# A change to a kernel

A Trainium2 kernel in raw Bass. Each change is traced through the code before it is run; then its result is given, and at the end why.

## The inputs

From the reference program:

~~~python
kernel_name = 'mk_adj_ffn_d1_adj_r2_8a59fe'
~~~

The reference program's inputs, by name, type and shape:

~~~text
x: float32 [8, 2048, 128]
adj: float32 [2048, 2048]
L0_gnn_W: float32 [128, 128]
L0_ffn_router_w: float32 [8, 128]
L0_ffn_w1: float32 [8, 128, 128]
L0_ffn_b1: float32 [8, 128]
L0_ffn_w2: float32 [8, 128, 128]
L0_ffn_b2: float32 [8, 128]
~~~

## The kernel

This version passes the check below. Parts that the changes do not touch are left out, as marked.

~~~python
import concourse.bass as bass
from concourse import mybir
from contextlib import ExitStack
FP32 = mybir.dt.float32
FP32R = mybir.dt.float32r
U32 = mybir.dt.uint32
ALU = mybir.AluOpType
ACT = mybir.ActivationFunctionType
AX = mybir.AxisListType
P = 128
class Plan:
    pass
def gnn_moe_kernel(nc, x, adj, gnn_w, router_w, w1, b1, w2, b2, out):
    B, N, D = x.shape
    E = router_w.shape[0]
    MB = N // P
    CW = 512
    NC = N // CW
    Q = CW // P
    U = NC * B
    PAIRS = B // 2
    v = Plan()
    v.x, v.adj, v.gnn_w, v.router_w, v.w1, v.b1, v.w2, v.b2, v.out = x, adj, gnn_w, router_w, w1, b1, w2, b2, out
    v.B, v.N, v.D, v.E, v.MB, v.CW, v.NC, v.Q, v.U, v.PAIRS = B, N, D, E, MB, CW, NC, Q, U, PAIRS
    v.EPS = 1e-5
    assert D == P and N % CW == 0 and B % 2 == 0 and E == 8 and PAIRS == NC
    v.s_dram = nc.dram_tensor("s_scratch", (NC, P, MB, CW), FP32, kind="Internal").ap()
    v.xn_dram = nc.dram_tensor("xn_scratch", (B, P, MB, D), FP32, kind="Internal").ap()
    v.z_dram = nc.dram_tensor("z_scratch", (U, P, 2, CW), FP32, kind="Internal").ap()
    v.c_dram = nc.dram_tensor("c_scratch", (U, 2 * E, CW), FP32, kind="Internal").ap()
    v.res_dram = nc.dram_tensor("res_scratch", (U, P, CW), FP32, kind="Internal").ap()
    ctx = ExitStack()
    with ctx:
        limit = nc.sbuf_usable_end
        cursor = [nc.sbuf_base]
        def sb(name, shape, dt, at=None):
            c = cursor if at is None else at
            size = 4
            for n in shape[1:]:
                size *= n
            c[0] = (c[0] + 63) // 64 * 64
            t = nc.alloc_sbuf_tensor_at(name, shape, dt, offset=c[0])
            c[0] += size
            return t
        def sem(name):
            return ctx.enter_context(nc.semaphore(name))
# ... lines 47 to 54 left out
        v.d_row = sb("d_row", [P, N], FP32)
        v.d_col = sb("d_col", [P, 2 * MB], FP32)
        base = cursor[0]
        at = [base]
        v.l_hi, v.l_lo, region = [None] * 2, [None] * 2, []
        for i in range(2):
            region.append(at[0])
            v.l_hi[i] = sb(f"l_hi{i}", [P, MB, CW], FP32R, at)
            region.append(at[0])
            v.l_lo[i] = sb(f"l_lo{i}", [P, MB, CW], FP32R, at)
        region.append(at[0])
        v.s_st = sb("s_st", [P, Q, CW], FP32, at)
        v.xn_in = [sb(f"xn_in{i}", [P, MB // 2, P], FP32, at) for i in range(2)]
        v.x_hi = [sb(f"x_hi{i}", [P, MB // 2, P], FP32R, at) for i in range(4)]
        v.x_lo = [sb(f"x_lo{i}", [P, MB // 2, P], FP32R, at) for i in range(4)]
# ... lines 70 to 91 left out
        v.sum_top = sb("sum_top", [P, Q], FP32, at)
        v.guarded = sb("guarded", [P, Q], FP32, at)
        v.inv_top = sb("inv_top", [P, Q], FP32, at)
        v.gate = sb("gate", [P, Q, E], FP32, at)
        v.gate_hl = sb("gate_hl", [P, Q, 2 * E], FP32, at)
        v.gate_t = sb("gate_t", [2 * E, CW], FP32, at)
        v.x_stats = sb("x_stats", [P, MB, 6], FP32, at)
        v.x_mv = sb("x_mv", [P, MB, 2], FP32, at)
        v.x_var = sb("x_var", [P, MB], FP32, at)
        v.x_rstd = sb("x_rstd", [P, MB], FP32, at)
        v.x_shift = sb("x_shift", [P, MB], FP32, at)
        assert at[0] <= limit, at
        at = [region[0]]
# ... lines 105 to 116 stand in the diff
        v.deg_parts = sb("deg_parts", [P, 2, MB], FP32, at)
        v.deg = sb("deg", [P, MB], FP32, at)
        v.deg_pos = sb("deg_pos", [P, MB], FP32, at)
        v.deg_safe = sb("deg_safe", [P, MB], FP32, at)
        v.deg_root = sb("deg_root", [P, MB], FP32, at)
        v.d_inv = sb("d_inv", [P, MB], FP32, at)
        v.diag_d = sb("diag_d", [P, Q, P], FP32, at)
        assert at[0] <= region[4] + Q * CW * 4, at
        at = [base]
        v.w_raw = sb("w_raw", [P, 2, E, P], FP32, at)
        v.b2_raw = sb("b2_raw", [P, P], FP32, at)
        v.pick_raw = sb("pick_raw", [P, E, P], FP32, at)
        v.w1_hi = sb("w1_hi", [P, E, P], FP32R, at)
# ... lines 130 to 139 left out
        R = v.R = 4
# ... lines 141 to 146 left out
        assert at[0] <= limit, at
# ... lines 148 to 158 left out
            def _(pe):
                setup.tensor(pe)
                graph.tensor(pe)
            @block.scalar
            def _(act):
                setup.scalar(act)
                graph.scalar(act)
            @block.vector
            def _(dve):
                setup.vector(dve)
                graph.vector(dve)
        build_experts(nc, sem, v)
def ln_program(nc, sem, v):
# ... lines 172 to 190 stand in the diff
        last.then_inc(ln.mv_done, 1)
        dve.wait_ge(ln.mv_done, n + 1)
        dve.tensor_scalar(v.x_var[:, ms[0]:ms[-1] + 1], v.x_mv[:, ms[0]:ms[-1] + 1, 1], EPS, None,
                          ALU.add).then_inc(ln.var_done, 1)
    def root(pool, b, half):
        part = slice(half * HB, (half + 1) * HB)
        pool.wait_ge(ln.var_done, 2 * b + half + 1)
        pool.tensor_tensor(out=v.x_rstd[:, part], in0=v.x_var[:, part], in1=v.neg_half[:, part],
                           op=ALU.pow).then_inc(ln.rstd_done, 1)
    def shift(dve, b, half):
        part = slice(half * HB, (half + 1) * HB)
        dve.wait_ge(ln.rstd_done, 2 * b + half + 1)
# ... lines 203 to 221 stand in the diff
    B, N, D, E, MB, CW, NC, Q = v.B, v.N, v.D, v.E, v.MB, v.CW, v.NC, v.Q
    low, up, s_low, s_up, s0 = v.low, v.up, v.s_low, v.s_up, v.s0
    ident, ones = v.ident, v.ones
    ln = v.ln = ln_program(nc, sem, v)
    low_in = [sem(f"low_in{i}") for i in range(3)]
    up_in = [sem(f"up_in{i}") for i in range(3)]
    consts_made = v.consts_made = sem("consts_made")
    turned = sem("turned")
    summed = sem("summed")
    relued = sem("relued")
    deg_added = sem("deg_added")
    low_out = [sem(f"low_out{i}") for i in range(2)]
    up_out = [sem(f"up_out{i}") for i in range(2)]
    deg_ready = v.deg_ready = sem("deg_ready")
    safe_step = sem("safe_step")
    root_ready = sem("root_ready")
    diag_ready = sem("diag_ready")
    d_spread = sem("d_spread")
    d_row_ready = v.d_row_ready = sem("d_row_ready")
    small_in = v.small_in = sem("small_in")
    v.small_loads = 3
    def groups(k):
        out = [("low", k, g, Q * g, min(Q, k + 1 - Q * g)) for g in range(k // Q + 1)]
        out += [("up", k, g, Q * g, min(Q, k - Q * g)) for g in range((k + Q - 1) // Q)]
        return out
# ... lines 247 to 253 stand in the diff
    def stores_before(k, up_to=None):
        same = [kk for kk in range(k % 2, k, 2)]
        return 16 * sum(len(low_stores(kk)) for kk in same), 16 * sum(kk >= Q for kk in same)
    v.s_stores = [(low_out[i], stores_before(MB + i)[0]) for i in range(2)]
    v.s_stores += [(up_out[i], stores_before(MB + i)[1]) for i in range(2)]
    def sync(sp):
        for k in range(MB):
            s = k % 3
            if k >= 3:
                sp.wait_ge(summed, last_of_step[k - 3])
            sp.dma_start(low[s][:, 0:(k + 1) * P], v.adj[k * P:(k + 1) * P, 0:(k + 1) * P]).then_inc(low_in[s], 16)
# ... lines 265 to 275 stand in the diff
        pool.memset(v.neg_half[:, :], -0.5).then_inc(consts_made, 1)
        for e in range(E):
            pool.memset(v.iota_e[:, :, e:e + 1], float(e)).then_inc(consts_made, 1)
# ... lines 279 to 286 stand in the diff
    def scalar(act):
        act.dma_start(v.gnn_w_sb[:, :], v.gnn_w).then_inc(small_in, 16)
        with nc.allow_non_contiguous_dma(reason="small transposed constants"):
            act.dma_start(v.rwt_sb[:, :], v.router_w.rearrange("e d -> d e")).then_inc(small_in, 16)
            act.dma_start(v.b1_sb[:, :], v.b1.rearrange("e h -> h e")).then_inc(small_in, 16)
        for n, (kind, k, g, j0, nj) in enumerate(every):
            act.wait_ge(summed, n + 1)
            owed_low, owed_up = stores_before(k)
            if kind == "low" and g == 1:
                wait(act, low_out[k % 2], owed_low)
            if kind == "up" and g == 0 and k >= Q:
                wait(act, up_out[k % 2], owed_up)
                act.wait_ge(deg_added, k - 2)
            src = v.total[n % 4][:, 0:nj * P]
            if kind == "low":
                dst = s0[:, k, 0:nj * P] if g == 0 else s_low[k % 2][:, j0 * P - CW:(j0 + nj) * P - CW]
                act.activation(dst, src, ACT.Relu, accum_out=v.deg_low[:, k, g:g + 1]).then_inc(relued, 1)
            else:
                dst = s0[:, j0:j0 + nj, k * P:(k + 1) * P] if k < Q else s_up[k % 2][:, j0:j0 + nj, :]
                act.activation(dst, src.rearrange("p (a f) -> p a f", f=P), ACT.Relu).then_inc(relued, 1)
            if n + 1 == last_of_step[k] and k >= Q:
                act.wait_ge(relued, n + 1)
                for c0, c1 in low_stores(k):
                    end = min((k + 1) * P, c1 * CW)
                    if c1 * CW <= (k + 1) * P:
                        act.dma_start(v.s_dram[c0:c1, :, k, :].rearrange("c p n -> p c n"),
                                      s_low[k % 2][:, c0 * CW - CW:end - CW].rearrange("p (c n) -> p c n", c=c1 - c0)
                                      ).then_inc(low_out[k % 2], 16)
                    else:
                        act.dma_start(v.s_dram[c0, :, k, 0:end - c0 * CW],
# ... lines 317 to 325 stand in the diff
    def tensor(pe):
        pe.wait_ge(consts_made, 4 + E)
        for n, (kind, k, g, j0, nj) in enumerate(every):
            s = k % 3
            if (kind, g) == ("low", 0):
                pe.wait_ge(low_in[s], 16 * (k // 3 + 1))
                if k:
                    pe.wait_ge(up_in[s], 16 * len([kk for kk in range(1, k + 1) if kk % 3 == s]))
            if n >= LNB:
                pe.wait_ge(summed, n - LNB + 1)
            bank = v.banks[n % LNB]
            for i in range(nj):
                j = j0 + i
                src = up[s][:, j, :] if kind == "low" and j < k else low[s][:, j * P:(j + 1) * P]
                last = pe.transpose(bank[:, i * P:(i + 1) * P], src, ident[:, :])
            last.then_inc(turned, 1)
# ... lines 342 to 347 left out
    def vector(dve):
        dve.memset(v.deg_low[:, :, :], 0.0).then_inc(deg_ready, 1)
        dve.memset(v.deg_up[:, :, :], 0.0).then_inc(deg_ready, 1)
        dve.wait_ge(deg_ready, 2)
        for n, (kind, k, g, j0, nj) in enumerate(every):
            s = k % 3
            dve.wait_ge(turned, n + 1)
            if n >= 4:
                dve.wait_ge(relued, n - 3)
            src = (low[s][:, j0 * P:(j0 + nj) * P] if kind == "low"
                   else up[s][:, j0:j0 + nj, :].rearrange("p a f -> p (a f)"))
            dve.tensor_tensor(out=v.total[n % 4][:, 0:nj * P], in0=v.banks[n % LNB][:, 0:nj * P], in1=src,
                              op=ALU.add).then_inc(summed, 1)
            if kind == "up" and j0 + nj == k:
# ... lines 362 to 372 stand in the diff
        dve.tensor_reduce(out=v.deg_parts[:, 1, :], in_=v.deg_up[:, :, :].rearrange("p k j -> p j k"),
                          axis=AX.X, op=ALU.add).then_inc(deg_ready, 1)
        dve.wait_ge(deg_ready, 3)
        dve.tensor_tensor(out=v.deg[:, :], in0=v.deg_parts[:, 0, :], in1=v.deg_parts[:, 1, :], op=ALU.add).then_inc(deg_ready, 1)
        dve.wait_ge(deg_ready, 4)
        dve.tensor_scalar(v.deg_pos[:, :], v.deg[:, :], 0.0, None, ALU.is_gt).then_inc(deg_ready, 1)
        dve.wait_ge(deg_ready, 5)
        dve.tensor_scalar(v.deg_parts[:, 0, :], v.deg_pos[:, :], -1.0, 1.0, ALU.mult, ALU.add).then_inc(safe_step, 1)
        dve.wait_ge(safe_step, 1)
        dve.scalar_tensor_tensor(out=v.deg_safe[:, :], in0=v.deg[:, :], scalar=0.5, in1=v.deg_parts[:, 0, :],
                                 op0=ALU.mult, op1=ALU.add).then_inc(deg_ready, 1)
        dve.wait_ge(root_ready, 1)
        dve.tensor_tensor(out=v.d_inv[:, :], in0=v.deg_root[:, :], in1=v.deg_pos[:, :], op=ALU.mult).then_inc(deg_ready, 1)
        dve.wait_ge(deg_ready, 7)
        for half in range(2):
# ... lines 388 to 392 left out
                              in1=v.d_inv[:, c * Q:(c + 1) * Q][:, :, None].to_broadcast([P, Q, P]),
                              op=ALU.mult).then_inc(diag_ready, 1)
    stage = Plan()
    stage.sync, stage.gpsimd, stage.tensor, stage.scalar, stage.vector = sync, gpsimd, tensor, scalar, vector
    return stage
def wait(eng, semaphore, n):
    if not isinstance(n, int) or n > 0:
        eng.wait_ge(semaphore, n)
def graph_stage(nc, sem, v):
    B, E, MB, CW, NC, Q, U, PAIRS = v.B, v.E, v.MB, v.CW, v.NC, v.Q, v.U, v.PAIRS
    ident = v.ident
    HB = MB // 2
# ... lines 405 to 412 stand in the diff
    l_made = sem("l_made")
    l_hi_done = sem("l_hi_done")
    l_lo_done = sem("l_lo_done")
    l_lo_early = sem("l_lo_early")
    acc_copied = sem("acc_copied")
    w_done = sem("w_done")
    x_res_in = sem("x_res_in")
    x1_done = sem("x1_done")
    mv_done = sem("mv_done")
    var_done = sem("var_done")
    rstd_done = sem("rstd_done")
    z_done = sem("z_done")
# ... lines 425 to 429 left out
    logits_done = sem("logits_done")
    logits_copied = sem("logits_copied")
    idx_done = sem("idx_done")
    shift_done = sem("shift_done")
    exp_done = sem("exp_done")
    route_step = sem("route_step")
    gate_done = sem("gate_done")
    gate_turned = sem("gate_turned")
    gate_copied = sem("gate_copied")
    res_stored = sem("res_stored")
    z_stored = sem("z_stored")
    gate_stored = sem("gate_stored")
# ... lines 442 to 447 stand in the diff
        for c in range(NC):
            for s in range(2):
                body(c, 0, s, B * c + s, False)
            end = PAIRS - (c in (0, NC - 1))
            with eng.Fori(1, end) as p:
                for s in range(2):
                    body(c, p, s, 2 * p + (B * c + s), False)
            if end < PAIRS:
                for s in range(2):
                    u = B * (c + 1) - 2 + s
                    body(c, PAIRS - 1, s, u, u == U - 1)
    def sync(sp):
        def load_s(c, r):
            first = (r + c) % NC * Q
            sp.wait_ge(l_lo_done, lows_before(c, r))
            sp.dma_start(v.s_st[:, :, :], v.s_dram[c][:, first:first + Q, :]).then_inc(s_loaded, 16)
        def load_x(c, b, u, half):
            wait(sp, x_lo_done, 2 * u + half - 1)
            for i in range(2):
                g = (c + 2 * half + i) % NC
                sp.dma_start(v.xn_in[half][:, i * Q:(i + 1) * Q, :],
                             v.xn_dram[b, :, g * Q:(g + 1) * Q, :]
# ... lines 470 to 481 stand in the diff
                for half in range(2):
                    load_x((u + 1) // B, (u + 1) % B, u + 1, half)
            wait(sp, x1_done, u)
            sp.dma_start(v.x_res[:, :, :],
                         v.x[b, c * CW:(c + 1) * CW, :].rearrange("(q p) f -> p q f", p=P)
                         ).then_inc(x_res_in, 16)
            if b % 2 == 0 and c + 1 < NC:
                if u == 0:
                    sp.wait_ge(l_lo_early, 2)
# ... lines 491 to 499 stand in the diff
                r = half * HB + i
                xh, xl = v.x_hi[2 * s + half][:, i, :], v.x_lo[2 * s + half][:, i, :]
                lh, ll = v.l_hi[c % 2][:, r, :], v.l_lo[c % 2][:, r, :]
                pe.matmul(acc[s][:, :], xh, lh, start=(r == 0), stop=False)
                pe.matmul(acc[s][:, :], xh, ll, start=False, stop=False)
                last = pe.matmul(acc[s][:, :], xl, lh, start=False, stop=(r == MB - 1))
            if blocks[-1] == HB - 1:
                last.then_inc(half_used, 1)
        def project(u):
            pe.wait_ge(acc_copied, u + 1)
            wait(pe, x1_done, u)
            for q in range(Q):
                last = pe.matmul(ps_w[:, q * P:(q + 1) * P], v.y_t[:, q * P:(q + 1) * P], v.gnn_w_sb[:, :],
                                 start=True, stop=True)
            last.then_inc(w_done, 1)
        def turn_z(u):
            pe.wait_ge(z_done, u + 1)
            for q in range(Q):
                last = pe.transpose(ps_z[:, q * P:(q + 1) * P], v.z[:, q, :], ident[:, :])
            last.then_inc(zt_done, 1)
        def route(u):
            pe.wait_ge(z_t_done, u + 1)
            wait(pe, logits_copied, u)
            for q in range(Q):
                last = pe.matmul(ps_r[:, q * E:(q + 1) * E], v.z_t[:, q * P:(q + 1) * P], v.rwt_sb[:, :],
                                 start=True, stop=True)
            last.then_inc(logits_done, 1)
        def turn_gate(u):
            pe.wait_ge(gate_done, u + 1)
            wait(pe, gate_copied, u)
            for q in range(Q):
                last = pe.transpose(ps_c[0:2 * E, q * P:(q + 1) * P], v.gate_hl[:, q, :], ident[:, :])
            last.then_inc(gate_turned, 1)
        def body(c, p, s, u, last):
            known = isinstance(u, int)
            if known and u == 0:
                pe.wait_ge(l_lo_early, 1)
                pe.wait_ge(v.small_in, 16 * v.small_loads)
            elif known and s == 0 and p == 0:
                pe.wait_ge(l_lo_done, lows_before(c + 1, 0))
            pe.wait_ge(x_lo_done, 2 * u + 1)
            wait(pe, acc_copied, u - 1)
            propagate(c, s, u, 0, range(0, Q))
            if not (known and u < 1):
                project(u - 1)
            if known and u == 0:
                pe.wait_ge(l_lo_done, 1)
            propagate(c, s, u, 0, range(Q, HB))
            if not (known and u < 2):
                turn_gate(u - 2)
            pe.wait_ge(x_lo_done, 2 * u + 2)
            if known and u == 0:
                pe.wait_ge(l_lo_early, 2)
            propagate(c, s, u, 1, range(0, Q))
            if not (known and u < 1):
                turn_z(u - 1)
            if known and u == 0:
                pe.wait_ge(l_lo_done, 2)
            propagate(c, s, u, 1, range(Q, HB))
            if not (known and u < 1):
                route(u - 1)
        over_units(pe, body)
        turn_gate(U - 2)
        project(U - 1)
        turn_z(U - 1)
        route(U - 1)
        turn_gate(U - 1)
    def scalar(act):
        def l_high(c, r):
            act.wait_ge(l_made, NC * c + r + 1)
            if c >= 2:
                act.wait_ge(half_used, 2 * B * (c - 1))
            src = v.s_st[:, :, :] if c else v.s0[:, r * Q:(r + 1) * Q, :]
            act.activation(v.l_hi[c % 2][:, bass.ds(r * Q, Q), :], src, ACT.Copy).then_inc(l_hi_done, 1)
        def x_high(u, half, s, chunk):
            if chunk:
                act.wait_ge(xn_loaded[half], 32 * u + (32 - 32 * B))
# ... lines 577 to 583 stand in the diff
            act.activation(v.y_t[:, :], acc[s][:, :], ACT.Copy).then_inc(acc_copied, 1)
        def copy_z(u):
            act.wait_ge(zt_done, u + 1)
            wait(act, logits_done, u)
            wait(act, z_lo_done, u)
            act.activation(v.z_t[:, :], ps_z[:, :], ACT.Copy).then_inc(z_t_done, 1)
            wait(act, z_stored, 16 * u)
            act.wait_ge(z_t_done, u + 1)
            act.activation(v.z_hl[:, 0, :], v.z_t[:, :], ACT.Copy).then_inc(z_hi_done, 1)
        def copy_gate(u):
            act.wait_ge(gate_turned, u + 1)
            wait(act, gate_stored, 16 * u)
            act.activation(v.gate_t[:, :], ps_c[0:2 * E, :], ACT.Copy).then_inc(gate_copied, 1)
            act.wait_ge(gate_copied, u + 1)
            act.dma_start(v.c_dram[bass.ds(u, 1)].rearrange("a e n -> (a e) n"), v.gate_t[:, :]).then_inc(gate_stored, 16)
        def store_z(u):
            act.wait_ge(res_done, u + 1)
            act.dma_start(v.res_dram[bass.ds(u, 1)].rearrange("a p n -> (a p) n"),
                          v.res[:, :, :].rearrange("p q f -> p (q f)")).then_inc(res_stored, 16)
            act.wait_ge(z_hi_done, u + 1)
            act.wait_ge(z_lo_done, u + 1)
            act.dma_start(v.z_dram[bass.ds(u, 1)].rearrange("a p h n -> (a p) h n"),
                          v.z_hl[:, :, :].bitcast(FP32)).then_inc(z_stored, 16)
# ... lines 607 to 638 stand in the diff
        copy_z(U - 1)
        store_z(U - 1)
        exps(U - 1)
        copy_gate(U - 1)
        act.wait_ge(gate_stored, 16 * U)
        act.wait_ge(res_stored, 16 * U)
        act.wait_ge(z_stored, 16 * U)
    def gpsimd(pool):
        def l_low(c, r):
            pool.wait_ge(l_hi_done, NC * c + r + 1)
            src = v.s_st[:, :, :] if c else v.s0[:, r * Q:(r + 1) * Q, :]
# ... lines 650 to 687 stand in the diff
        def make_l(c, r):
            if c:
                dve.wait_ge(s_loaded, 16 * (NC * (c - 1) + r + 1))
            group = v.s_st if c else v.s0[:, r * Q:(r + 1) * Q, :]
            for j in range(Q):
                last = dve.scalar_tensor_tensor(
                    out=group[:, j, :], in0=group[:, j, :], scalar=v.d_col[:, bass.ds((r + c) * Q + j, 1)],
                    in1=v.d_row[:, c * CW:(c + 1) * CW], op0=ALU.mult, op1=ALU.mult)
            if isinstance(r, int) and r == 0:
                last.then_inc(l_scaled, 1)
                dve.wait_ge(l_scaled, c + 1)
                for j in range(Q):
                    part = group[:, j, j * P:(j + 1) * P]
                    last = dve.tensor_tensor(out=part, in0=part, in1=ident[:, :], op=ALU.add)
            last.then_inc(l_made, 1)
        def l_low_early(r):
            dve.wait_ge(l_hi_done, r + 1)
            dve.tensor_tensor(out=v.l_lo[0][:, r * Q:(r + 1) * Q, :], in0=v.s0[:, r * Q:(r + 1) * Q, :],
                              in1=v.l_hi[0][:, r * Q:(r + 1) * Q, :].bitcast(FP32), op=ALU.subtract).then_inc(l_lo_early, 1)
        def mid(u):
            dve.wait_ge(w_done, u + 1)
            dve.wait_ge(x_res_in, 16 * u + 16)
            wait(dve, res_done, u)
# ... lines 711 to 714 left out
            for q in range(Q):
                last = dve.bn_stats(out=v.stats[:, q, :], in_=v.x1[:, q, :])
            dve.drain()
            for q in range(Q):
                last = dve.bn_aggr(out=v.mv[:, q, :], in_=v.stats[:, q, :])
            last.then_inc(mv_done, 1)
# ... lines 721 to 723 left out
            wait(dve, zt_done, u)
            for q in range(Q):
                last = dve.tensor_scalar(v.z[:, q, :], v.x1[:, q, :], v.mv[:, q, 0:1], v.rstd[:, q:q + 1],
                                         ALU.subtract, ALU.mult)
            last.then_inc(z_done, 1)
            dve.wait_ge(z_done, u + 1)
            wait(dve, res_stored, 16 * u)
            dve.tensor_tensor(out=v.res[:, :, :], in0=v.x1[:, :, :], in1=v.z[:, :, :], op=ALU.add).then_inc(res_done, 1)
        def z_low(u):
            dve.wait_ge(z_hi_done, u + 1)
            dve.tensor_tensor(out=v.z_hl[:, 1, :], in0=v.z_t[:, :], in1=v.z_hl[:, 0, :].bitcast(FP32),
                              op=ALU.subtract).then_inc(z_lo_done, 1)
        def gates_first(u):
# ... lines 737 to 743 left out
            for q in range(Q):
                last = dve.max_index(out=v.top_idx[:, q, :], in_max=v.top_val[:, q, :], in_values=logits[:, q, :])
            last.then_inc(idx_done, 1)
            wait(dve, exp_done, u)
            dve.tensor_tensor(out=v.shifted[:, :, :], in0=logits[:, :, :], in1=v.top_val[:, :, 0:1].to_broadcast([P, Q, E]),
                              op=ALU.subtract).then_inc(shift_done, 1)
        def gates_second(u):
# ... lines 751 to 777 left out
            wait(dve, gate_turned, u)
            dve.tensor_copy(v.gate_hl[:, :, 0:E].bitcast(FP32R), v.gate[:, :, :]).then_inc(gate_step, 1)
            dve.wait_ge(gate_step, 2 * u + 2)
            dve.tensor_tensor(out=v.gate_hl[:, :, E:2 * E].bitcast(FP32R), in0=v.gate[:, :, :],
                              in1=v.gate_hl[:, :, 0:E], op=ALU.subtract).then_inc(gate_done, 1)
        dve.wait_ge(v.deg_ready, 9)
        dve.wait_ge(v.d_row_ready, 1)
        make_l(0, 0)
        make_l(0, 1)
        l_low_early(0)
        make_l(0, 2)
        make_l(0, 3)
        l_low_early(2)
# ... lines 791 to 812 stand in the diff
        gates_second(U - 2)
        mid(U - 1)
        z_low(U - 1)
        gates_first(U - 1)
        gates_second(U - 1)
    stage = Plan()
    stage.sync, stage.gpsimd, stage.tensor, stage.scalar, stage.vector = sync, gpsimd, tensor, scalar, vector
    return stage
def build_experts(nc, sem, v):
    B, E, CW, NC, Q, U, PAIRS, R = v.B, v.E, v.CW, v.NC, v.Q, v.U, v.PAIRS, v.R
    T = E * U
    ps_h = [v.banks[0], v.banks[1]]
    ps_g = [v.banks[2], v.banks[3]]
# ... lines 826 to 847 left out
    stored = [sem(f"stored{i}") for i in range(2)]
    def over_units(eng, body):
        for s in range(2):
            body(0, s, s)
        with eng.Fori(1, U // 2) as h:
            for s in range(2):
                body(h, s, 2 * h + s)
    with nc.Block() as block:
        @block.sync
        def _(sp):
# ... lines 858 to 863 left out
            def body(h, s, u):
                if not isinstance(u, int):
                    u = sp.snap(u)
                wait(sp, h_done, E * (u - 1) if isinstance(u, int) else E * u - E)
                sp.dma_start(v.z_e[s][:, :, :].bitcast(FP32),
                             v.z_dram[bass.ds(u, 1)].rearrange("a p h n -> (a p) h n")).then_inc(z_in[s], 16)
                wait(sp, o_done, E * (u - 1) - E + 1 if isinstance(u, int) else E * u - 2 * E + 1)
                wait(sp, g_done, E * (u - 1) if isinstance(u, int) else E * u - E)
                sp.dma_start(v.c_e[s][0:2 * E, :].bitcast(FP32),
                             v.c_dram[bass.ds(u, 1)].rearrange("a e n -> (a e) n")).then_inc(c_in[s], 16)
                wait(sp, fin_done, u - 1)
# ... lines 875 to 878 left out
        def _(pool):
# ... lines 880 to 887 left out
            def store(h, s, u):
                pool.wait_ge(fin_done, u + 1)
                if isinstance(u, int):
                    b, n = u % B, u // B * CW
                else:
                    b, n = u & (B - 1), (u // B) * CW
                rows = v.out[bass.ds(b, 1)][:, bass.ds(n, CW), :]
                pool.dma_start(rows.rearrange("a (q p) f -> p (a q) f", p=P),
                               v.fin[s][:, :].rearrange("p (q f) -> p q f", f=P)).then_inc(stored[s], 16)
            over_units(pool, store)
            for s in range(2):
                pool.wait_ge(stored[s], 16 * (U // 2))
        @block.tensor
        def _(pe):
            def up_product(s, u, e):
# ... lines 903 to 907 left out
                wait(pe, gelu_done, t - 1)
# ... lines 909 to 911 left out
                wait(pe, gated_done, t - 1)
                pe.matmul(ps_g[k][:, :], v.pick[:, e, :], v.c_e[s][:, :], start=True, stop=True).then_inc(g_done, 1)
            def down_product(s, u, e):
                t = E * u + e
                if e == 0:
                    wait(pe, ot_copied, u - 1)
# ... lines 918 to 924 left out
            def turn_out(u):
                pe.wait_ge(ot_copied, u + 1)
                wait(pe, fin_done, u)
                for q in range(Q):
                    last = pe.transpose(ps_t[:, q * P:(q + 1) * P], v.o_t[:, q * P:(q + 1) * P], v.ident[:, :])
                last.then_inc(o_turned, 1)
            pe.wait_ge(w_hi_made, 4)
            pe.wait_ge(w_lo_made, 3)
            def body(h, s, u):
                known = isinstance(u, int)
                for e in range(E):
# ... lines 936 to 938 left out
                    elif not (known and u == 0):
                        down_product(1 - s, u - 1, E + e - LAG)
                    if e == 4 and not (known and u == 0):
                        turn_out(u - 1)
            over_units(pe, body)
            for e in range(E - LAG, E):
                down_product(1, U - 1, e)
            turn_out(U - 1)
        @block.scalar
        def _(act):
            for i, half in enumerate((v.w1_hi, v.w2_hi)):
                act.wait_ge(weights_in[i], 16)
                act.activation(half[:, :, :], v.w_raw[:, i, :, :], ACT.Copy).then_inc(w_hi_made, 1)
            act.wait_ge(b2_in, 32)
            act.activation(v.b2_hi[:, :], v.b2_raw[:, :], ACT.Copy).then_inc(w_hi_made, 1)
            act.wait_ge(consts_made, 5)
            act.activation(v.pick[:, :, :], v.pick_raw[:, :, :], ACT.Copy).then_inc(w_hi_made, 1)
            def gelu(u, e):
                t = E * u + e
                act.wait_ge(h_done, t + 1)
                wait(act, gated_done, t - R + 1)
                act.activation(v.act_h[e % R][:, :], ps_h[e % 2][:, :], ACT.Gelu,
                               bias=v.b1_sb[:, e:e + 1]).then_inc(gelu_done, 1)
            def high(u, e):
                t = E * u + e
                act.wait_ge(gated_done, t + 1)
                wait(act, o_done, t - R + 1)
                act.activation(v.g_hi[e % R][:, :], v.gated[e % R][:, :], ACT.Copy).then_inc(hi_done, 1)
            def copy_out(u, s):
                act.wait_ge(o_done, E * u + E)
                wait(act, o_turned, u)
                act.activation(v.o_t[:, :], ps_o[s][:, :], ACT.Copy).then_inc(ot_copied, 1)
            def body(h, s, u):
                known = isinstance(u, int)
                for e in range(E):
                    gelu(u, e)
                    if e >= 1:
                        high(u, e - 1)
                    elif not (known and u == 0):
                        high(u - 1, E - 1)
                    if e == 3 and not (known and u == 0):
                        copy_out(u - 1, 1 - s)
            over_units(act, body)
            high(U - 1, E - 1)
            copy_out(U - 1, 1)
        @block.vector
        def _(dve):
# ... lines 986 to 988 left out
            for i, (hi, lo) in enumerate(((v.w1_hi, v.w1_lo), (v.w2_hi, v.w2_lo))):
                dve.wait_ge(w_hi_made, i + 1)
                dve.tensor_tensor(out=lo[:, :, :], in0=v.w_raw[:, i, :, :], in1=hi[:, :, :].bitcast(FP32),
                                  op=ALU.subtract).then_inc(w_lo_made, 1)
            dve.wait_ge(w_hi_made, 3)
            dve.tensor_tensor(out=v.b2_lo[:, :], in0=v.b2_raw[:, :], in1=v.b2_hi[:, :].bitcast(FP32),
                              op=ALU.subtract).then_inc(w_lo_made, 1)
            def scale(u, e):
# ... lines 997 to 999 left out
                wait(dve, hi_done, t - R + 1)
                dve.tensor_tensor(out=v.gated[e % R][:, :], in0=ps_g[e % 2][:, :], in1=v.act_h[e % R][:, :],
                                  op=ALU.mult).then_inc(gated_done, 1)
            def low(u, e):
                dve.wait_ge(hi_done, E * u + e + 1)
                dve.tensor_tensor(out=v.g_lo[e % R][:, :], in0=v.gated[e % R][:, :],
                                  in1=v.g_hi[e % R][:, :].bitcast(FP32), op=ALU.subtract).then_inc(lo_done, 1)
            def finish(u, s):
                dve.wait_ge(o_turned, u + 1)
                dve.wait_ge(r_in[s], 8 * u + (16 - 8 * s))
                wait(dve, stored[s], 8 * u - 8 * s)
                dve.tensor_tensor(out=v.fin[s][:, :], in0=ps_t[:, :], in1=v.r_e[s][:, :], op=ALU.add).then_inc(fin_done, 1)
            def body(h, s, u):
                known = isinstance(u, int)
                for e in range(E):
                    scale(u, e)
                    if e >= 1:
                        low(u, e - 1)
                    elif not (known and u == 0):
                        low(u - 1, E - 1)
                    if e == 6 and not (known and u == 0):
                        finish(u - 1, 1 - s)
            over_units(dve, body)
            low(U - 1, E - 1)
            finish(U - 1, 1)
# ... lines 1025 to 1039 left out
~~~

## The check

Each version is built for the chip and then run in the instruction-level simulator with its race detector on. The run must end, and the outputs must be finite and agree with the reference within bounds. A version can fail by a data race, a semaphore race, a deadlock, NaN or inf, wrong values, a read of memory that it has not written, or a refusal by the build. The simulator fills memory that was never written with NaN and refuses most reads of bytes that still belong to an earlier tile. The race detector takes semaphore waits and drains, with what follows from them, as order. Queue order serves between TensorE's matmuls and transposes, except in the row-tile case below; on another engine it does not order a compute instruction's write after an earlier compute instruction's read, whatever the distance. It also counts as data races, when nothing orders them, two engines on one PSUM bank and 32-partition quadrant, reads included; two matmuls from different row tiles of one tiling mode into one bank and quadrant; and two Pool instructions in which different Q7 cores both read or both write the same 16 partitions, the cores being counted from each operand's start partition. A wait on an engine's compute instruction covers its earlier compute instructions. Most reads of SBUF or PSUM bytes last written under another tensor's name are refused, padding included.

## Change 1, to the kernel above

~~~diff
--- before.py
+++ after.py
@@ -105,12 +105,16 @@
         v.low = [sb(f"low{i}", [P, N], FP32, at) for i in range(3)]
         v.up = [sb(f"up{i}", [P, MB - 1, P], FP32, at) for i in range(3)]
         v.total = [sb(f"total{i}", [P, CW], FP32, at) for i in range(4)]
-        assert at[0] <= region[2], at
+        assert at[0] <= region[2] - Q * CW * 4, at
+        at = [region[2] - Q * CW * 4]
+        v.s_low = [sb("s_low0", [P, N - CW], FP32, at), None]
         at = [region[2]]
         v.s0 = sb("s0", [P, MB, CW], FP32, at)
-        v.s_low = [sb(f"s_low{i}", [P, N - CW], FP32, at) for i in range(2)]
+        v.s_low[1] = sb("s_low1", [P, N - CW], FP32, at)
         v.s_up = [sb(f"s_up{i}", [P, MB - 1, P], FP32, at) for i in range(2)]
-        assert at[0] <= region[4], at
+        assert at[0] <= region[4] - Q * CW * 4, at
+        v.x_raw = [sb("x_raw0", [P, MB, P], FP32, [region[4] - Q * CW * 4]),
+                   sb("x_raw1", [P, MB, P], FP32, [region[3] - Q * CW * 4])]
         at = [region[4]]
         v.deg_low = sb("deg_low", [P, MB, NC], FP32, at)
         v.deg_up = sb("deg_up", [P, MB, MB], FP32, at)
@@ -172,19 +176,26 @@
     B, MB, EPS = v.B, v.MB, v.EPS
     HB = MB // 2
     ln = Plan()
-    ln.loaded = [sem(f"ln_loaded{i}") for i in range(2)]
+    ln.loaded = [sem(f"ln_loaded{i}") for i in range(4)]
     ln.mv_done = sem("ln_mv_done")
     ln.var_done = sem("ln_var_done")
     ln.rstd_done = sem("ln_rstd_done")
     ln.shift_done = sem("ln_shift_done")
     ln.done = sem("ln_done")
+    ln.x_hi_done = sem("x_hi_done")
+    ln.x_lo_done = sem("x_lo_done")
     ln.stored = [sem(f"ln_stored{i}") for i in range(2)]
-    def statistics(dve, b, half):
+    def loads_until(b, s):
+        if isinstance(b, int) and b < 2:
+            return 16 * (b + 1)
+        return 8 * b + 32 if s == 0 else 8 * b - 8
+    def statistics(dve, b, half, s):
         n = 2 * b + half
+        raw = 0 if isinstance(b, int) and b < 2 else s
         ms = range(half * HB, (half + 1) * HB)
-        dve.wait_ge(ln.loaded[half], 16 * b + 16)
+        dve.wait_ge(ln.loaded[2 * raw + half], loads_until(b, s))
         for m in ms:
-            dve.bn_stats(out=v.x_stats[:, m, :], in_=v.xn_in[half][:, m - half * HB, :])
+            dve.bn_stats(out=v.x_stats[:, m, :], in_=v.x_raw[raw][:, m, :])
         dve.drain()
         for m in ms:
             last = dve.bn_aggr(out=v.x_mv[:, m, :], in_=v.x_stats[:, m, :])
@@ -203,19 +214,35 @@
         wait(dve, ln.done, 2 * b + half - 1)
         dve.scalar_tensor_tensor(out=v.x_shift[:, part], in0=v.x_mv[:, part, 0], scalar=-1.0, in1=v.x_rstd[:, part],
                                  op0=ALU.mult, op1=ALU.mult).then_inc(ln.shift_done, 1)
-    def apply(act, b, half):
+    def apply(act, b, half, s):
+        raw = 0 if isinstance(b, int) and b < 2 else s
+        wait(act, ln.x_lo_done, 2 * b + half - 1)
+        if not isinstance(b, int) or b > 0:
+            act.wait_ge(ln.stored[half], 16 * b)
         act.wait_ge(ln.shift_done, 2 * b + half + 1)
         for i in range(HB):
             m = half * HB + i
-            part = v.xn_in[half][:, i, :]
-            last = act.activation(part, part, ACT.Identity, bias=v.x_shift[:, m:m + 1], scale=v.x_rstd[:, m:m + 1])
+            last = act.activation(v.xn_in[half][:, i, :], v.x_raw[raw][:, m, :], ACT.Identity,
+                                  bias=v.x_shift[:, m:m + 1], scale=v.x_rstd[:, m:m + 1])
         last.then_inc(ln.done, 1)
     def load(sp, b, half):
+        raw = 0 if b < 2 else b % 2
+        if b == 1 or b == 2 or b >= 4:
+            before = b - 1 if b <= 2 else b - 2
+            sp.wait_ge(ln.done, 2 * before + half + 1)
         rows = v.x[b, half * HB * P:(half + 1) * HB * P, :]
-        sp.dma_start(v.xn_in[half][:, :, :], rows.rearrange("(m p) f -> p m f", p=P)).then_inc(ln.loaded[half], 16)
+        sp.dma_start(v.x_raw[raw][:, half * HB:(half + 1) * HB, :],
+                     rows.rearrange("(m p) f -> p m f", p=P)).then_inc(ln.loaded[2 * raw + half], 16)
     def store(sp, b, half):
         sp.wait_ge(ln.done, 2 * b + half + 1)
         sp.dma_start(v.xn_dram[b, :, half * HB:(half + 1) * HB, :], v.xn_in[half][:, :, :]).then_inc(ln.stored[half], 16)
+    def high(act, u, half, s):
+        act.activation(v.x_hi[2 * s + half][:, :, :], v.xn_in[half][:, :, :], ACT.Copy).then_inc(ln.x_hi_done, 1)
+    def low(pool, u, half, s):
+        pool.wait_ge(ln.x_hi_done, 2 * u + half + 1)
+        pool.tensor_tensor(out=v.x_lo[2 * s + half][:, :, :], in0=v.xn_in[half][:, :, :],
+                           in1=v.x_hi[2 * s + half][:, :, :].bitcast(FP32), op=ALU.subtract).then_inc(ln.x_lo_done, 1)
+    ln.high, ln.low = high, low
     ln.statistics, ln.root, ln.shift, ln.apply, ln.load, ln.store = statistics, root, shift, apply, load, store
     return ln
 def setup_stage(nc, sem, v):
@@ -247,7 +274,7 @@
     every = [g for k in range(MB) for g in groups(k)]
     last_of_step = [sum(len(groups(kk)) for kk in range(k + 1)) for k in range(MB)]
     LNB = 4
-    LN_AFTER, APPLY_AFTER = MB // 2, MB // 2 + 2
+    STATS_AFTER, APPLY_AFTER = (5, 9), (7, 11)
     def low_stores(k):
         whole = (k + 1) // Q
         return [(c0, c1) for c0, c1 in ((1, whole), (whole, whole + 1)) if c1 > c0 >= 1 and c0 * Q <= k]
@@ -265,11 +292,16 @@
             if k:
                 sp.dma_start(up[s][:, 0:k, :],
                              v.adj[0:k * P, k * P:(k + 1) * P].rearrange("(j p) n -> p j n", p=P)).then_inc(up_in[s], 16)
-            if k == 4:
+            if k == 3:
                 for half in range(2):
                     ln.load(sp, 0, half)
+            if k == APPLY_AFTER[0] + 3:
+                for half in range(2):
+                    ln.store(sp, 0, half)
+                    ln.load(sp, 1, half)
         for half in range(2):
-            ln.store(sp, 0, half)
+            ln.store(sp, 1, half)
+            ln.load(sp, 2, half)
     def gpsimd(pool):
         pool.memset(ident[:, :], 0.0).then_inc(consts_made, 1)
         pool.memset(ones[:, :], 1.0).then_inc(consts_made, 1)
@@ -279,8 +311,12 @@
         pool.wait_ge(consts_made, 3 + E)
         pool.affine_select(out=ident[:, :], in_=ident[:, :], compare_op=ALU.not_equal, fill=1.0,
                            base=0, pattern=[[-1, P]], channel_multiplier=1).then_inc(consts_made, 1)
-        for half in range(2):
-            ln.root(pool, 0, half)
+        for b in range(2):
+            for half in range(2):
+                ln.root(pool, b, half)
+            if b == 0:
+                for half in range(2):
+                    ln.low(pool, 0, half, 0)
         pool.wait_ge(deg_ready, 6)
         pool.tensor_tensor(out=v.deg_root[:, :], in0=v.deg_safe[:, :], in1=v.neg_half[:, :],
                            op=ALU.pow).then_inc(root_ready, 1)
@@ -317,9 +353,14 @@
                                       s_low[k % 2][:, c0 * CW - CW:end - CW]).then_inc(low_out[k % 2], 16)
                 act.dma_start(v.s_dram[k // Q, :, 0:k, (k % Q) * P:(k % Q + 1) * P],
                               s_up[k % 2][:, 0:k, :]).then_inc(up_out[k % 2], 16)
-            if n + 1 == last_of_step[APPLY_AFTER]:
+            if k in APPLY_AFTER and n + 1 == last_of_step[k]:
+                b = APPLY_AFTER.index(k)
                 for half in range(2):
-                    ln.apply(act, 0, half)
+                    ln.apply(act, b, half, b)
+                if b == 0:
+                    act.wait_ge(ln.done, 2)
+                    for half in range(2):
+                        ln.high(act, 0, half, 0)
         for c in range(NC):
             act.wait_ge(d_spread, c + 1)
             act.activation(v.d_row[:, c * CW:(c + 1) * CW], v.banks[4 + c % 2][:, :], ACT.Copy).then_inc(d_row_ready, 1)
@@ -362,11 +403,12 @@
                 dve.wait_ge(relued, n + 1)
                 part = s0[:, 0:k, k * P:(k + 1) * P] if k < Q else s_up[k % 2][:, 0:k, :]
                 dve.tensor_reduce(out=v.deg_up[:, k, 0:k], in_=part, axis=AX.X, op=ALU.add).then_inc(deg_added, 1)
-            if n + 1 == last_of_step[LN_AFTER]:
+            if k in STATS_AFTER and n + 1 == last_of_step[k]:
+                b = STATS_AFTER.index(k)
                 for half in range(2):
-                    ln.statistics(dve, 0, half)
+                    ln.statistics(dve, b, half, b)
                 for half in range(2):
-                    ln.shift(dve, 0, half)
+                    ln.shift(dve, b, half)
         dve.wait_ge(relued, len(every))
         dve.wait_ge(deg_added, MB - 1)
         dve.tensor_reduce(out=v.deg_parts[:, 0, :], in_=v.deg_low[:, :, :], axis=AX.X, op=ALU.add)
@@ -405,8 +447,6 @@
     acc = [v.banks[0], v.banks[1]]
     ps_w, ps_z, ps_r, ps_c = v.banks[2], v.banks[3], v.banks[4], v.banks[5]
     xn_loaded = [sem(f"xn_loaded{i}") for i in range(2)]
-    x_hi_done = sem("x_hi_done")
-    x_lo_done = sem("x_lo_done")
     half_used = sem("half_used")
     s_loaded = sem("s_loaded")
     l_scaled = sem("l_scaled")
@@ -442,6 +482,7 @@
     gate_step = sem("gate_step")
     ROUTE_STEPS = 8
     ln = v.ln
+    x_hi_done, x_lo_done = ln.x_hi_done, ln.x_lo_done
     def lows_before(c, r):
         return NC * c + r - 2
     def over_units(eng, body):
@@ -470,12 +511,13 @@
                              ).then_inc(xn_loaded[half], 16)
         for c, b in ((c, b) for c in range(NC) for b in range(B)):
             u = B * c + b
-            if u + 1 < B:
+            if u + 3 < B:
+                if u == 0:
+                    sp.wait_ge(l_lo_done, 2)
+                    sp.wait_ge(l_lo_early, 2)
                 for half in range(2):
-                    sp.wait_ge(x_lo_done, 2 * u + half + 1)
-                    sp.wait_ge(ln.stored[half], 16 * u + 16)
-                    ln.load(sp, u + 1, half)
-            elif u + 1 < U:
+                    ln.load(sp, u + 3, half)
+            if B <= u + 1 < U:
                 if u + 1 == B:
                     for half in range(2):
                         sp.wait_ge(ln.stored[half], 16 * B)
@@ -491,9 +533,9 @@
                     for stored, count in v.s_stores:
                         sp.wait_ge(stored, count)
                 load_s(c + 1, b // 2)
-            if u + 1 < B:
+            if u + 2 < B:
                 for half in range(2):
-                    ln.store(sp, u + 1, half)
+                    ln.store(sp, u + 2, half)
     def tensor(pe):
         def propagate(c, s, u, half, blocks):
             for i in blocks:
@@ -577,7 +619,7 @@
             else:
                 act.wait_ge(ln.done, 2 * u + half + 1)
             wait(act, half_used, 2 * u + half - 3)
-            act.activation(v.x_hi[2 * s + half][:, :, :], v.xn_in[half][:, :, :], ACT.Copy).then_inc(x_hi_done, 1)
+            ln.high(act, u, half, s)
         def copy_acc(u, s):
             act.wait_ge(half_used, 2 * u + 2)
             wait(act, w_done, u)
@@ -607,32 +649,29 @@
         def exps(u):
             act.wait_ge(shift_done, u + 1)
             act.activation(v.expo[:, :, :], v.shifted[:, :, :], ACT.Exp).then_inc(exp_done, 1)
-        x_high(0, 0, 0, 0)
-        x_high(0, 1, 0, 0)
         for r in range(NC):
             l_high(0, r)
         def body(c, p, s, u, last):
             known = isinstance(u, int)
-            ln_next = c == 0 and not (known and u + 1 >= B)
+            ln_ahead = c == 0 and not (known and u + 2 >= B)
+            chunk = c > 0 or (known and u + 1 >= B)
             if not (known and u < 2):
                 exps(u - 2)
-            if ln_next:
-                ln.apply(act, u + 1, 0)
             if not last:
-                x_high(u + 1, 0, 1 - s, not ln_next)
-            if not ln_next and not last:
-                x_high(u + 1, 1, 1 - s, True)
+                x_high(u + 1, 0, 1 - s, chunk)
+                x_high(u + 1, 1, 1 - s, chunk)
             if not (known and u < 2):
                 copy_gate(u - 2)
             if s == 1 and c + 1 < NC:
                 l_high(c + 1, p)
+            if ln_ahead:
+                ln.apply(act, u + 2, 0, s)
             if not (known and u < 1):
                 copy_z(u - 1)
                 store_z(u - 1)
+            if ln_ahead:
+                ln.apply(act, u + 2, 1, s)
             copy_acc(u, s)
-            if ln_next:
-                ln.apply(act, u + 1, 1)
-                x_high(u + 1, 1, 1 - s, False)
         over_units(act, body)
         exps(U - 2)
         copy_gate(U - 2)
@@ -650,38 +689,29 @@
             pool.tensor_tensor(out=v.l_lo[c % 2][:, bass.ds(r * Q, Q), :], in0=src,
                                in1=v.l_hi[c % 2][:, bass.ds(r * Q, Q), :].bitcast(FP32),
                                op=ALU.subtract).then_inc(l_lo_done, 1)
-        def x_low(u, half, s):
-            pool.wait_ge(x_hi_done, 2 * u + half + 1)
-            pool.tensor_tensor(out=v.x_lo[2 * s + half][:, :, :], in0=v.xn_in[half][:, :, :],
-                               in1=v.x_hi[2 * s + half][:, :, :].bitcast(FP32), op=ALU.subtract).then_inc(x_lo_done, 1)
         def rstds(u):
             pool.wait_ge(var_done, u + 1)
             pool.tensor_tensor(out=v.rstd[:, :], in0=v.var_eps[:, :], in1=v.neg_half[:, 0:Q],
                                op=ALU.pow).then_inc(rstd_done, 1)
-        x_low(0, 0, 0)
-        x_low(0, 1, 0)
         l_low(0, 1)
+        for stored, count in v.s_stores:
+            pool.wait_ge(stored, count)
         l_low(0, 3)
         def body(c, p, s, u, last):
             known = isinstance(u, int)
-            ln_next = c == 0 and not (known and u + 1 >= B)
-            if ln_next:
-                ln.root(pool, u + 1, 0)
-                if not (known and u < 1):
-                    rstds(u - 1)
-                x_low(u + 1, 0, 1 - s)
-                ln.root(pool, u + 1, 1)
-                if s == 1:
-                    l_low(c + 1, p)
-                x_low(u + 1, 1, 1 - s)
-                return
+            ln_ahead = c == 0 and not (known and u + 2 >= B)
             if not last:
-                x_low(u + 1, 0, 1 - s)
-            rstds(u - 1)
+                ln.low(pool, u + 1, 0, 1 - s)
+            if ln_ahead:
+                ln.root(pool, u + 2, 0)
+            if not (known and u < 1):
+                rstds(u - 1)
             if not last:
-                x_low(u + 1, 1, 1 - s)
+                ln.low(pool, u + 1, 1, 1 - s)
             if s == 1 and c + 1 < NC:
                 l_low(c + 1, p)
+            if ln_ahead:
+                ln.root(pool, u + 2, 1)
         over_units(pool, body)
         rstds(U - 1)
     def vector(dve):
@@ -791,22 +821,22 @@
         dve.wait_ge(v.d_row_ready, NC)
         def body(c, p, s, u, last):
             known = isinstance(u, int)
-            ln_next = c == 0 and not (known and u + 1 >= B)
-            if ln_next:
-                ln.statistics(dve, u + 1, 0)
+            ln_ahead = c == 0 and not (known and u + 2 >= B)
+            if ln_ahead:
+                ln.statistics(dve, u + 2, 0, s)
             if not (known and u < 2):
                 gates_second(u - 2)
-            if ln_next:
-                ln.shift(dve, u + 1, 0)
+            if ln_ahead:
+                ln.shift(dve, u + 2, 0)
             if not (known and u < 1):
                 mid(u - 1)
             if s == 0 and c + 1 < NC:
                 make_l(c + 1, p)
             if not (known and u < 1):
                 z_low(u - 1)
-            if ln_next:
-                ln.statistics(dve, u + 1, 1)
-                ln.shift(dve, u + 1, 1)
+            if ln_ahead:
+                ln.statistics(dve, u + 2, 1, s)
+                ln.shift(dve, u + 2, 1)
             if not (known and u < 1):
                 gates_first(u - 1)
         over_units(dve, body)
~~~

### Trace

1. The hunks in order.
 - Layout: `s_low0` moves to `region[2] - Q*CW*4`; new `x_raw0` at `region[4]-8192` and `x_raw1` at `region[3]-8192`; two asserts tighten.
 - `ln_program`: four `loaded` semaphores, `x_hi_done`/`x_lo_done` moved in, `loads_until`, statistics read `x_raw`, apply writes `xn_in` from `x_raw`, new `high`/`low`.
 - Setup: statistics after steps 5 and 9, apply after 7 and 11, sync loads b=0 at k=3, stores 0 and loads 1 at k=10, then stores 1 and loads 2. Pool does roots 0 and 1 and `low(0)`; ACT does `high(0)`.
 - Graph sync: `load(u+3)`, `store(u+2)`. ACT, Pool and DVE bodies: layer norm of u+2, high/low of u+1. Pool waits on `s_stores` before `l_low(0, 3)`.

2. Sizes. Step 11 exists and `PAIRS == NC`; MB=16, NC=4, B=8, U=32 fit the asserts. Each region is 16·512·4 = 32768 bytes. low 24576 + up 23040 + total 8192 = 55808, against 65536−8192 = 57344: it fits. `s_low0` takes 6144 of the 8192 behind it. From `region[2]`: s0 32768 + s_low1 6144 + s_up 15360 = 54272, limit 57344: it fits. `x_raw` takes 16·128·4 = 8192, exactly each slot.

3. What lies beneath? `s_low0` covers l_lo0 rows 12..15, written only by `l_low(0, 3)`. Pool now waits for every `s_stores` count first, and ACT issues those stores after `relued`. PE reads these rows after `l_lo_done` 2. That overlap is ordered.

4. `x_raw1` covers s0 rows 12..15. Does `load(3)` overrun a reader? Sync at u=0 waits `l_lo_done` 2 and `l_lo_early` 2. The second `l_lo_done` is `l_low(0, 3)`, which waited `l_hi_done` 4, hence `l_made` 4. ACT, DVE and Pool are all finished with group 3. The stores read only `s_low`/`s_up`. Closed.

5. The other end: l_hi1 rows 12..15 are written by `l_high(1, 3)` at u=7. The last `x_raw1` reader is `apply(7)` at u=5. ACT order alone does not order a write after a read, but at u=6 `x_high(7, …)` has chunk False and waits `ln.done` 15 and 16. The statistics reads precede `shift_done`, which apply awaited. `x_raw0` under l_lo1 rows 12..15 ends with b=6, and Pool's `l_low(1, 3)` follows through `l_hi_done`.

6. Load counts. Slot 0 holds b=0,1,2,4,6: 16,32,48,64,80. `loads_until` gives 16, 32, then 8b+32 = 48, 64, 80. Slot 1 holds 3,5,7: 16,32,48; 8b−8 gives the same. Parity of u+2 equals s, also in the Fori with u=2..5. Reuse: load 1 waits done(0), load 2 done(1), load 4 done(2), load 5 done(3), so no two loads on one semaphore are in flight, which the Trainium skill (DMA page) warns about.

7. `xn_in` reuse. `apply(b, half)` waits `x_lo_done` 2b+half−1, the count of `low(b-1, half)`, and `stored` 16b. For b=2: 3 and 32; `store(1)` is in setup. `high` precedes `low` by `x_hi_done`. At u=7 `load_x` waits `stored` 128 and `x_lo_done` 15/16. Both former readers are covered.

8. `x_rstd` is single. `load(3)` has no `ln.done` wait, so can `root(3, 0)` overwrite it under `apply(2, 0)`? At u=1 Pool runs `ln.low(2, 0)` first: it waits `x_hi_done` 5, from `high(2, 0)`, issued after ACT waited `ln.done` 5. That is `apply(2, 0)`. `root(3, 1)` comes after `low(2, 1)`, waiting 6 in the same way. In setup, `root(1, half)` follows `loaded` 32, which follows `ln.done` half+1. Closed.

9. The other small tiles. `x_mv`: shift(b) reads and the next `bn_aggr` writes, with `dve.drain()` between. `x_var`: shift waited `rstd_done`. `x_shift`: DVE waits `ln.done` 2b+half−1, the count of apply(b−1, half). `x_hi` reuse: `half_used` 2u+half−3 remains; for u=2 half 0 it is 1, unit 0's first half. `x_lo` inherits that through `x_hi_done`. The first write of slots 0,1 by setup lies beyond `s_st`, clear of the deg tiles.

10. Deadlock in setup. DVE at step 5 needs load 0 (k=3) and Pool root 0. ACT after step 7 applies and runs high. Sync at k=10 needs `summed` through step 7 and `ln.done` 1,2: met. DVE after step 9 waits for load 1, issued there; `root(1)` waits behind `low(0)`, which needs only ACT after step 7. ACT after 11 needs `stored` 16, from k=10. It runs.

11. Deadlock in the graph, u=0. ACT high(1) needs `ln.done` 3,4: setup. Pool low(1,0), root(2,0). DVE statistics(2,0) needs load 2: setup. make_l(1,0) needs `load_s`, which sync issues before `store(2)`. Pool's low(1,1) and root(2,1) then release statistics/shift(2,1), apply(2,1) and `copy_acc(0)`.

12. u=1. ACT high(2) needs `ln.done` 5,6 and `half_used` 1,2. l_high(1,0) needs `l_made` 5, from DVE body 0. apply(3,0) needs `stored` 48, `x_lo_done` 5 and shift 7; DVE shifts before `mid(0)`, and Pool's root(3,0) precedes `rstds(0)`. `copy_z(0)` comes before apply(3,1), and DVE's `z_low(0)` before statistics(3,1). Pool's last root(3,1) needs only that. No ring.

13. Middle, u=4: statistics(6,0) needs load 6, issued at sync u=3 after done(4), which ACT body 2 made. Gates: `copy_gate(2)` needs `gates_second(2)` and PE `turn_gate(2)`, whose `project(3)` needs copy_acc(3). Satisfied. Last, u=6,7: ln_ahead False; u=7 takes chunk True and `xn_loaded` 32·8+32−256 = 32, sync having issued it under `B <= u + 1 < U`. `store(7)` falls at u=5, before the 128 wait.

14. Legality. Pool gets only SBUF operands, ACT Identity keeps pointer bias and scale, FP32R outputs are used as before. `x_raw` is written by whole-half DMAs before each read, under its own name.

15. The faults looked for all close. The riskiest new access is `load(3)` into s0's last quarter, closed by `sp.wait_ge(l_lo_done, 2)` with `l_lo_early` 2; next is `root(3, half)` on `x_rstd`, closed by `ln.low` before it. The forecast is a pass, with some doubt over lines left out.

Verdict before the run: it passes the check (chance of passing: 87 in 100).

### Result

The version passed the check.

## Why change 1 passed

A near version failed with a data race:

~~~text
RaceCondition: Single-core race (core 0)
READ(x_raw0_121) without proper synchronization with prior op WRITE(x_raw0_121) that updates ln_loaded0 to 48, but this READ only waited on ln_loaded0 >= 32. The prior op is SDMA packets on HWDGE queue of SP (qSPDynamicHW) engines 0,1,2,3,4,5,6,7,8,9,10,11,12,13,14,15 (#38 on engine 0).
Prior Instruction I-228 :  SP DMACopy wait:S[ln_done]>=3 out=[dt.float32@x_raw0_121_set:[[2048, 128], [128, 8], [1, 128]]] in=[dt.float32@in_x_set+524288:[[128, 128], [16384, 8], [1, 128]]] queue=qSPDynamicHW mode=Copy oob_is_err=True cce_op=AluOpType.bypass single_packet=False ant_dge_precooked=True  update:S[ln_loaded0]+=16
[cut]
~~~

From that version to this one:

~~~diff
--- before.py
+++ after.py
@@ -189,5 +189,5 @@
         if isinstance(b, int) and b < 2:
             return 16 * (b + 1)
-        return 8 * b + 16 if s == 0 else 8 * b - 8
+        return 8 * b + 32 if s == 0 else 8 * b - 8
     def statistics(dve, b, half, s):
         n = 2 * b + half
~~~

The easiest place to break is the count in `loads_until`. Slot 0 of `x_raw` carries batches 0, 1, 2, 4 and 6, so `ln.loaded[0]` and `ln.loaded[1]` reach 16, 32, 48, 64 and 80. For batch 2 and later even batches, `8 * b + 32` gives exactly 48, 64 and 80. Slot 1 carries 3, 5 and 7, and `8 * b - 8` gives 16, 32 and 48.

The near version returned `8 * b + 16`: 32 for batch 2, already met by the load of batch 1. The message shows this. I-228 writes `x_raw0` from `in_x_set+524288`, which is two batches of 262144 elements. It raises `ln_loaded0` to 48, while the read waited for 32. The reader is likely a `bn_stats` of `ln.statistics(dve, u + 2, 0, s)` at u=0, since its instruction is not printed. By the same formula batches 4 and 6 would wait for 48 and 64, one load short each (not run).

The deciding rule is that a reader of `x_raw` must be ordered, by its own wait or through another engine's, after the full count of its own load. The Trainium skill's DMA page says that only the full increment means the data has landed; the race detector's message reports a read that waited for less. Reuse of the slot is ordered the other way by `sp.wait_ge(ln.done, 2 * before + half + 1)`, which also keeps two loads off one semaphore.

On a chip. No chip run of this version is shown, and a pass in the simulator leaves that open.

The trace in hindsight. The forecast was right. Step 6 decided it: its counts 48, 64, 80 and 16, 32, 48 recount correctly, and the first three are what the near version missed. Two steps have false words. Step 3 says that `s_low0` covers `l_lo0` rows 12..15, "written only by `l_low(0, 3)`": its 6144 bytes are three rows of 2048, 12 to 14, and `l_low(2, 3)` writes `v.l_lo[0]` again, long after the setup stores that Pool has already awaited, so the ordering found there stands. Step 11 says Pool's work must "release statistics/shift(2,1)", but `statistics` waits on no Pool work, only on `ln.loaded` and on `ln.mv_done`, which its own `bn_aggr` raises; Pool's `root(2, 1)` releases `shift`, and `low(1, 1)` with that shift releases `apply(2, 1)`. No ring follows from the correction. The pass settles, for the simulator, the doubt over left-out lines in step 15.

To carry over. When loads are moved onto rotating slots with unequal prologue use, list the batches that each slot's semaphore counts and compare every reader's wait with that cumulative value, at the first batch after the prologue above all.
